# Adapter normalisation, then a shared expert and top-two routed expert feed-forward

A Trainium2 kernel in raw Bass, and a series of changes to it. Each change is traced through the code, then its result is given.

Five engine programs run side by side and are ordered only by semaphores. A static loop over s from FIRST to NS normalises pairs of batches, gates them, scatters their rows into xs_d by expert and runs the shared expert through gemm1 and gemm2. A second loop over NX = 39 tiles of 256 rows gathers rows, runs the routed experts with expert_gemm1 and expert_gemm2, and adds the results into the output. The weights arrive as 18 units: load_shared, for units 0 and 1, or load_stage fills one of two stage slots, and unit_sums, unit_bound, unit_scale, unit_high and unit_low turn each unit into two fp16 halves in wreg. Positions in the tile loop are chunks, 4n + c, and late(n, c, d) decides at which chunk an engine handles a unit from EARLY on.

## The inputs

The reference program's inputs, by name, type and shape:

~~~text
x: float32 [16, 256, 256]
itok_B_0_6: int32 [16]
L0_cond_down_w: float32 [8, 256, 128]
L0_cond_down_b: float32 [8, 128]
L0_cond_up_w: float32 [8, 128, 256]
L0_cond_up_b: float32 [8, 256]
L0_cond_ln_g: float32 [8, 256]
L0_cond_ln_b: float32 [8, 256]
L0_ffn_gate_w: float32 [256, 8]
L0_ffn_gate_b: float32 [8]
L0_ffn_sh_w1: float32 [256, 1024]
L0_ffn_sh_b1: float32 [1024]
L0_ffn_sh_w2: float32 [1024, 256]
L0_ffn_sh_b2: float32 [256]
L0_ffn_ew1: float32 [8, 256, 1024]
L0_ffn_eb1: float32 [8, 1024]
L0_ffn_ew2: float32 [8, 1024, 256]
L0_ffn_eb2: float32 [8, 256]
~~~

## The kernel

This version passes the check below. Parts that the changes do not touch are left out, as marked.

~~~python
import itertools
from contextlib import ExitStack
import concourse.bass as bass
from concourse import mybir
F32 = mybir.dt.float32
F16 = mybir.dt.float16
I32 = mybir.dt.int32
U32 = mybir.dt.uint32
ALU = mybir.AluOpType
ACT = mybir.ActivationFunctionType
AX = mybir.AxisListType
B, S, D = 16, 256, 256
NE, I = 8, 1024
P = 128
NP = B // 2
TS = 256
NF = 2 * B * S // TS
NX = NF - 1 + NE
CAP = B * S + TS
ROWS = NE * CAP + TS
RH = 2 * D + 8
EXPMASK = 0x7F800000
TINY = 1e-30
NOWHERE = 1 << 20
NM = NE + 4
FIRST = -7
NS = 4 * NP
def base(p):
    return 7 * p // 2 + FIRST
def at(s, o):
    return [p for p in range(NP) if s - base(p) == o]
UNITS = [(NE, 0), (NE, 1)] + [(e, m) for e in range(NE) for m in range(2)]
NU = len(UNITS)
EARLY = 4
START = [-6, -2, 24, 27]
PACE = 8
def early(s, d):
    return [u for u in range(EARLY) if s == START[u] + d]
def late(n, c, d):
    return [u for u in range(EARLY, NU) if 4 * n + c - PACE * (u - EARLY) == d]
def adaln_moe(nc, x, xt, ids, wpack, vecs, gnb, gate_w, gate_b, w1, w2, b1, b2, out):
    ctx = ExitStack()
    with ctx:
        def sb(name, shape, dt):
            return ctx.enter_context(nc.sbuf_tensor(name, shape, dt))
        def sem(name):
            return ctx.enter_context(nc.semaphore(name))
        xs_d = nc.dram_tensor("xs_rows", (ROWS, RH // 2), I32, kind="Internal").ap()
        wreg = sb("wreg", [P, NE * 4096], F32)
        hf = sb("hf", [P, 4, 512], F32)
        hh = sb("hh", [P, 2, 4096], F16)
        hl = sb("hl", [P, 2, 4096], F16)
        stage = sb("stage", [P, 2, 2048], F32)
        xT16 = sb("xT16", [P, 3, 2048], F16)
        b2w = sb("b2w", [P, 2, 2, D], F32)
        b2t = sb("b2t", [P, 3, D], F32)
        b2s = sb("b2s", [P, D], F32)
        prm = sb("prm", [P, NE + 1, 16], F32)
        prme = sb("prme", [P, 3, 16], F32)
        ident = sb("ident", [P, P], F32)
        b1t = sb("b1t", [P, NE + 1, 8], F32)
        mxa = sb("mxa", [P, NM], F32)
        sm = sb("sm", [P, 20], F32)
        xgm = sb("xgm", [P, 6, 2, 4], F32)
        wsel = sb("wsel", [P, 4, 3, 2], F32)
        etab = sb("etab", [1, 4 * NX + NE], I32)
        we = wreg[:, :].bitcast(F16)
        weu = we.rearrange("p (e m h n) -> p e m h n", e=NE, m=2, h=2)
        wsh = weu[:, NE - 1, :, :, :]
        def carve(first, end, *sizes):
            ends = list(itertools.accumulate(sizes, initial=first))
            assert ends[-1] <= end, (ends[-1], end)
            return [wreg[:, a:a + n] for a, n in zip(ends, sizes)]
        SLOT = [4096 * i for i in range(NE + 1)]
# ... lines 75 to 89 left out
        gwh = gwh_.bitcast(F16).rearrange("p (k n) -> p k n", k=2)
        idt = idt_[0:1, :].bitcast(I32)
        ups = ups_.rearrange("p (s d) -> p s d", s=3)
        gbs = gbs_.rearrange("p (s q d) -> p s q d", s=4, q=2)
# ... lines 94 to 99 left out
        MQ = MQ_.rearrange("p (r i q e) -> p r i q e", r=2, q=2, e=NE)
        PQ = PQ_.rearrange("p (i q e) -> p i q e", q=2, e=NE)
        pos = pos_.bitcast(I32).rearrange("p (r i q) -> p r i q", r=3, q=2)
        rw = rw_.rearrange("p (k i) -> p k i", i=4)
        xr = xr_.bitcast(F16).rearrange("p (r i n) -> p r i n", r=3, n=RH)
        acc = acc_.rearrange("p (r i d) -> p r i d", r=6, d=D)
        zpad = zpad_.bitcast(F16).rearrange("p (j n) -> p j n", j=2)
        ltri = ltri_[0:1, :].rearrange("p (a b) -> p a b", b=NE)
        t0 = t0_[0:1, :].rearrange("p (k e) -> p k e", e=NE)
# ... lines 109 to 111 left out
        H = [ctx.enter_context(nc.psum_tensor(f"H{i}", [P, 512], F32)) for i in range(4)]
        Y = [ctx.enter_context(nc.psum_tensor(f"Y{i}", [P, 512], F32)) for i in range(2)]
        U = ctx.enter_context(nc.psum_tensor("U", [P, 512], F32))
        Z = ctx.enter_context(nc.psum_tensor("Z", [P, 512], F32))
        XS, XI, XM = sm[:, 0:1], sm[:, 1:2], sm[:, 2:3]
        HI_, TMP, WI, HB = sm[:, 3:4], sm[:, 4:5], sm[:, 5:6], sm[:, 6:7]
        XN, GM, TMP2 = sm[:, 7:8], sm[:, 8:9], sm[:, 9:10]
        small_max = sm[0:NM, 10:11]
        GS, GI, LS = sm[:, 11:12], sm[:, 14:15], sm[:, 15:16]
        M = H[3]
        LG = M[:, 0:64].rearrange("p (i n) -> p i n", i=4)
        RANK = M[:, 64:96].rearrange("p (i e) -> p i e", e=NE)
        COUNT = M[:, 96:104]
        def bound(u):
            return (M if u < 2 else U)[:, 0:P]
        def part(u):
            return sm[:, 16 + u % 2:17 + u % 2]
        def scale_of(u):
            return sm[:, 12 + u % 2:13 + u % 2]
        def unit_dst(u):
            ex, m = UNITS[u]
            return wsh[:, m, :, :] if ex == NE else weu[:, ex, m, :, :]
        def xT16_of(p):
            return xT16[:, p % 3, :].rearrange("p (a t) -> p a t", a=4)
        def xTe_of(n):
            return xT16[:, (0, 0, 2)[n % 3], (n % 3 == 1) * 1024:(n % 3 == 1) * 1024 + 1024].rearrange("p (a t) -> p a t", a=4)
# ... lines 138 to 140 left out
        def yo_of(n):
            return (hhw, hlw)[n % 2]
        def acc_of(b):
            return acc[:, b // 2 % 6, 2 * (b % 2):2 * (b % 2) + 2, :]
        def yb_of(b):
            return yb[:, b // 2 % 2, b % 2, :]
        def bc(ap, shape):
            return ap.broadcast_to(shape)
# ... lines 149 to 173 left out
        def scattered(eng):
            for i in range(3):
                eng.wait_ge(d_row[i], 16 * 8 * len(range(i, NP, 3)))
        def stored(eng):
            for i in range(6):
                eng.wait_ge(d_out[i], 32 * len(range(i, NP, 6)))
# ... lines 180 to 185 left out
        def sync_program(sp):
            def load_x(b):
                if b >= 12:
                    sp.wait_ge(d_out[b // 2 % 6], 32)
                sp.dma_start(acc_of(b), x[b].rearrange("(j p) d -> p j d", p=P)).then_inc(d_x[b % 12], 16)
            def load_xT(b):
                if b >= 3:
                    sp.wait_ge(p_z, b - 2)
                sp.dma_start(xT[:, b % 3, :], xt[b].rearrange("p k n -> p (k n)")).then_inc(d_xT[b % 3], 16)
            def load_adapter(b):
# ... lines 196 to 199 left out
                sp.dma_start(wpk[:, b % 3, :], wpack[bass.ds(r, 1), :, :].rearrange("a p n -> p (a n)")).then_inc(d_wp[b % 3], 16)
                sp.dma_start(ups[:, b % 3, :], vecs[bass.ds(r, 1), 0:D].broadcast_to([P, D])).then_inc(d_up[b % 3], 16)
            def load_gb(b):
                if b >= 4:
                    sp.wait_ge(q_xn, b - 3)
                r = sp.value_load(idt[0:1, b:b + 1], min_val=0, max_val=NE - 1)
                sp.dma_start(gbs[:, b % 4, :, :].rearrange("p q d -> p (q d)"), vecs[bass.ds(r, 1), D:3 * D].broadcast_to([P, 2 * D])).then_inc(d_gb[b % 4], 16)
            def turn_rows(p):
                sp.wait_ge(v_xl, p + 1)
                if p >= 3:
                    sp.wait_ge(p_h, 8 * (p - 2))
                    sp.wait_ge(p_lg, p - 2)
                for i in range(4):
                    sp.dma_start_transpose(xT16_of(p)[:, :, i * P:(i + 1) * P], xr[:, p % 3, i, 0:2 * D]).then_inc(d_tr[p % 3], 16)
            def load_stage(u):
                if u >= 2:
                    sp.wait_ge(v_low, u - 1)
                src, dst = stage_source(u)
                sp.dma_start(dst, src).then_inc(d_st[u % 2], 16)
            def store_out(b):
                sp.wait_ge(v_acc, b + 1)
                sp.dma_start(out[b].rearrange("(j p) d -> p j d", p=P), acc_of(b)).then_inc(d_out[b // 2 % 6], 16)
            def pad(e):
                r = sp.value_load(etab[0:1, 4 * NX + e:4 * NX + e + 1], min_val=0, max_val=ROWS - TS)
                sp.dma_start(xs_d[bass.ds(r, TS), :].rearrange("(j p) n -> p j n", p=P), zpad[:, :, :].bitcast(I32)).then_inc(d_pad, 16)
            def load_rows(n):
                if n == 0:
                    scattered(sp)
                    sp.wait_ge(d_pad, 16 * (NE + 1))
                if n < 3:
                    sp.wait_ge(p_h, 8 * (NP - 1))
                    sp.wait_ge(p_lg, NP - 1)
                else:
                    sp.wait_ge(pe_h, 4 * (n - 2))
                r = sp.value_load(etab[0:1, NX + n:NX + n + 1], min_val=0, max_val=ROWS - TS)
                sp.dma_start_transpose(xTe_of(n), xs_d[bass.ds(r, TS), 0:D].bitcast(F16)).then_inc(d_xe[n % 3], 16)
                if n >= 6:
                    sp.wait_ge(d_add, 32 * (n - 5))
                sp.dma_start(xgm[:, n % 6, :, :], xs_d[bass.ds(r, TS), D:RH // 2].bitcast(F32).rearrange("(j p) d -> p j d", p=P)).then_inc(d_me[n % 6], 16)
                if n >= 3:
                    sp.wait_ge(q_b2, 3 * (n - 2))
                e = sp.value_load(etab[0:1, n:n + 1], min_val=0, max_val=NE - 1)
                sp.dma_start(b2t[:, n % 3, :], b2[bass.ds(e, 1), :].broadcast_to([P, D])).then_inc(d_b2[n % 3], 16)
            sp.dma_start(idt[:, :], ids.rearrange("(a b) -> a b", a=1)).then_inc(d_ids, 16)
            load_xT(0)
# ... lines 245 to 255 left out
            load_x(3)
            for s in range(FIRST, NS):
                for p in at(s, -2):
                    if p >= 2:
                        load_x(2 * p)
                        load_x(2 * p + 1)
                    for b in range(max(3, 2 * p), 2 * p + 2):
                        load_xT(b)
                        load_adapter(b)
                for p in at(s, -1):
                    if p:
                        load_gb(2 * p)
                        load_gb(2 * p + 1)
                for p in at(s, 6):
                    turn_rows(p)
                if s >= 6 and s % 2 == 0:
                    store_out((s - 6) // 2)
                for u in range(2, EARLY):
                    if s == START[u] - 1:
                        load_stage(u)
                if s == 0:
                    sp.wait_ge(v_zpad, 1)
                    sp.dma_start(xs_d[NE * CAP:ROWS, :].rearrange("(j p) n -> p j n", p=P), zpad[:, :, :].bitcast(I32)).then_inc(d_pad, 16)
                    sp.dma_start(b2s[:, :], b2[NE:NE + 1, :].broadcast_to([P, D])).then_inc(d_b2s, 16)
                if s == 26:
                    sp.wait_ge(v_ptab, 1)
                    for e in range(NE):
                        pad(e)
                if s == 27:
                    sp.wait_ge(v_etab, 1)
                if s == 30:
                    for n in range(2):
                        load_rows(n)
            load_stage(EARLY)
            for b in range(B - 3, B):
                store_out(b)
            for n in range(NX + 1):
                if n + 2 < NX:
                    load_rows(n + 2)
                for c in range(4):
                    for u in late(n, c, -8):
                        load_stage(u)
            sp.wait_ge(d_add, 32 * NX)
        def gpsimd_program(pool):
            pool.memset(ident[:, :], 0.0).then_inc(q_set, 1)
            pool.memset(ones[:, :], 1.0).then_inc(q_set, 1)
            pool.memset(onesf[:, :], 1.0).then_inc(q_set, 1)
            pool.memset(half[:, :], -0.5).then_inc(q_set, 1)
            pool.wait_ge(q_set, 4)
            pool.affine_select(out=ident[:, :], in_=ident[:, :], compare_op=ALU.not_equal, fill=1.0, base=0,
                               pattern=[[-1, P]], channel_multiplier=1).then_inc(q_ident, 1)
            pool.affine_select(out=tri[:, :], in_=ones[:, :], compare_op=ALU.is_gt, fill=0.0, base=0,
                               pattern=[[1, P]], channel_multiplier=-1).then_inc(q_tri, 1)
            pool.iota(t3_[:, 0:NX].bitcast(I32), pattern=[[1, NX]], base=0, channel_multiplier=0).then_inc(q_iota, 1)
            def xb(b):
                pool.wait_ge(d_up[b % 3], 16 * (b // 3 + 1))
                pool.wait_ge(d_x[b % 12], 16 * (b // 12 + 1))
                if b >= 4:
                    pool.wait_ge(v_xl, b // 2 - 1)
# ... lines 315 to 318 left out
            def root(p):
                pool.wait_ge(v_var, p + 1)
                pool.tensor_tensor(rs[:, p % 2, 1, :], rs[:, p % 2, 0, :], half[:, :], ALU.pow).then_inc(q_root, 1)
# ... lines 322 to 325 left out
            def residual(b):
                pool.wait_ge(q_xn, b + 1)
                pool.tensor_tensor(acc_of(b), acc_of(b), yb_of(b).rearrange("p (j d) -> p j d", j=2), ALU.add).then_inc(q_acc, 1)
            def tokens(p):
                if p >= 3:
                    pool.wait_ge(d_row[p % 3], 16 * 8 * (p // 3))
                pool.iota(xr[:, p % 3, :, 2 * D + 6:RH].bitcast(I32), pattern=[[P, 4], [0, 1]], base=512 * p, channel_multiplier=1).then_inc(q_tok, 1)
            def scatter(p, i):
                pool.wait_ge(v_pos, p + 1)
# ... lines 335 to 337 left out
                for q in range(2):
                    pool.indirect_dma_start(xs_d, bass.IndirectOffsetOnAxis(pos[:, p % 3, i, q:q + 1], 0), xr[:, p % 3, i, :].bitcast(I32), None).then_inc(d_row[p % 3], 16)
            for s in range(FIRST, NS):
                for p in at(s, 11):
                    scatter(p, 2)
# ... lines 343 to 359 left out
            def weigh_bias(n):
# ... lines 361 to 364 left out
                for j in range(2):
                    pool.tensor_scalar(b2w[:, n % 2, j, :], b2t[:, n % 3, :], wsel[:, n % 4, 0, j:j + 1], None, ALU.mult).then_inc(q_b2, 1)
                pool.wait_ge(q_b2, 3 * n + 2)
                pool.wait_ge(ae_b2, 2 * n + 2)
                pool.tensor_tensor(b2w[:, n % 2, :, :], b2w[:, n % 2, :, :], b2f[:, :, :], ALU.add).then_inc(q_b2, 1)
            def add_rows(n):
# ... lines 371 to 373 left out
                for j in range(2):
                    pool.indirect_dma_start(out_rows, bass.IndirectOffsetOnAxis(xgm[:, n % 6, j, 3:4].bitcast(I32), 0), yo_of(n)[:, j, :],
                                            None, bounds_check=B * S - 1, oob_is_err=False, compute_op=ALU.add).then_inc(d_add, 16)
            weigh_bias(0)
# ... lines 378 to 382 left out
        def scalar_program(act):
            def load_shared(m):
                src, dst = stage_source(m)
                act.dma_start(dst, src).then_inc(d_st[m], 16)
            for dst, src in ((gnb_t[:, :], gnb.rearrange("t e (a c) -> (t e a) c", c=32)),
                             (b1t[:, :, :], b1),
                             (gw[:, :, :], gate_w.rearrange("(k p) e -> p k e", p=P)),
                             (gb[:, :], gate_b.rearrange("(a e) -> a e", a=1).broadcast_to([P, NE]))):
                act.dma_start(dst, src, allow_slow_non_contiguous=True).then_inc(d_small, 16)
            load_shared(0)
# ... lines 393 to 410 left out
            def exps(p):
                act.wait_ge(v_sc, p + 1)
                act.activation(EX[:, p % 2, :, :], EX[:, p % 2, :, :], ACT.Exp).then_inc(a_ex, 1)
            def unit_out_free(u):
                ex, m = UNITS[u]
                if m == 0 and ex == 2:
# ... lines 417 to 419 left out
                    act.wait_ge(v_etab, 1)
                    act.wait_ge(d_pad, 16 * (NE + 1))
                    scattered(act)
                if m == 0 and ex == 4:
# ... lines 424 to 426 left out
            def unit_sums(u):
                unit_out_free(u)
                act.wait_ge(d_st[u % 2], 16 * (u // 2 + 1))
                if u >= 2:
                    act.wait_ge(p_sum, u - 1)
                act.activation(unit_dst(u)[:, 0, :], stage[:, u % 2, :], ACT.Abs, accum_out=part(u)).then_inc(a_sum, 1)
            def unit_high(u):
                act.wait_ge(a_sum, u + 1)
                act.wait_ge(v_scale, u + 1)
                act.activation(unit_dst(u)[:, 0, :], stage[:, u % 2, :], ACT.Copy, scale=scale_of(u)).then_inc(a_high, 1)
            def gelu(t, c):
                g = 8 * t + c
                pr = prm[:, NE, :]
                act.wait_ge(p_h, g + 1)
                act.wait_ge(v_scale, 1)
                if g >= 4:
                    act.wait_ge(v_lo, (g - 4) // 2 + 1)
                act.activation(hf[:, g % 4, :], H[g % 3][:, :], ACT.Gelu_apprx_tanh, bias=pr[:, c:c + 1], scale=pr[:, 8:9]).then_inc(a_g, 1)
            def high_h(t, q):
                pr = prm[:, NE, :]
                g = 8 * t + 2 * q
                act.wait_ge(a_g, g + 2)
                if t >= 2:
                    act.wait_ge(p_y, 2 * (t - 1))
                act.activation(hh[:, t % 2, q * 1024:(q + 1) * 1024], hf[:, g % 4:g % 4 + 2, :].rearrange("p a n -> p (a n)"), ACT.Copy, scale=pr[:, 9:10]).then_inc(a_hh, 1)
            for s in range(FIRST, NS):
                t, q = s // 4, s % 4
                if s >= 0:
# ... lines 455 to 465 left out
                for p in at(s, 4):
                    norm(p)
                for u in early(s, 3):
                    unit_high(u)
                if s == FIRST + 1:
                    load_shared(1)
                for u in early(s, 0):
                    unit_sums(u)
            def gelu_tile(n, c):
                pr = prme[:, n % 3, :]
                act.wait_ge(pe_h, 4 * n + c + 1)
                if c == 0:
                    if n >= 3:
                        act.wait_ge(v_yo, n - 2)
                    e = act.value_load(etab[0:1, n:n + 1], min_val=0, max_val=NE - 1)
                    act.activation(pr[:, 0:12], prm[:, bass.ds(e, 1), 0:12].rearrange("p a n -> p (a n)"), ACT.Copy).then_inc(ae_prm, 1)
                    act.wait_ge(ae_prm, n + 1)
                if n:
                    act.wait_ge(ve_lo, 4 * (n - 1) + c + 1)
                else:
                    act.wait_ge(v_lo, 4 * NP)
                for half in range(2):
                    ch = 2 * c + half
                    act.activation(hf[:, c, half * 256:(half + 1) * 256], H[c][:, half * 256:(half + 1) * 256],
                                   ACT.Gelu_apprx_tanh, bias=pr[:, ch:ch + 1], scale=pr[:, 8:9]).then_inc(ae_g, 1)
            def first_bias(n):
                act.wait_ge(v_sel, n + 1)
                if n:
                    act.wait_ge(q_b2, 3 * n)
                else:
                    act.wait_ge(d_b2s, 16)
                for j in range(2):
                    act.activation(b2f[:, j, :], b2s[:, :], ACT.Copy, scale=wsel[:, n % 4, 2, j:j + 1]).then_inc(ae_b2, 1)
            for n in range(NX):
                for c in range(4):
                    gelu_tile(n, c)
                    if c == 1 and n:
                        first_bias(n - 1)
                    for u in late(n, c, 4):
                        unit_high(u)
                    for u in late(n, c, 0):
                        unit_sums(u)
            first_bias(NX - 1)
        def vector_program(dve):
            own = itertools.count(1)
            def pow2(src, inverse, scale, tmp=TMP):
                dve.tensor_scalar(tmp.bitcast(I32), src.bitcast(I32), EXPMASK, None, ALU.bitwise_and).then_inc(v_own, 1)
                dve.wait_ge(v_own, next(own))
                dve.tensor_scalar(inverse, tmp, TINY, 2.0 ** -14, ALU.max, ALU.mult).then_inc(v_own, 1)
                dve.wait_ge(v_own, next(own))
                return dve.reciprocal(scale, inverse)
            dve.memset(zpad[:, :, :], 0.0).then_inc(v_own, 1)
            dve.wait_ge(v_own, next(own))
            dve.memset(zpad[:, :, 2 * D + 6:RH].bitcast(I32), NOWHERE).then_inc(v_zpad, 1)
            dve.memset(Mp[:, :, :, :], 0.0).then_inc(v_own, 1)
            next(own)
            dve.memset(mxs[:, NE + 1:NE + 3], 0.0).then_inc(v_own, 1)
# ... lines 523 to 533 left out
            dve.wait_ge(q_iota, 1)
            dve.tensor_copy(k_iota[:, :], t3_[:, 0:NX].bitcast(I32)).then_inc(v_own, 1)
            dve.wait_ge(v_own, next(own))
            dve.tensor_copy(prm[:, :, 11:12], k_iota[:, 0:NE + 1].unsqueeze(2)).then_inc(v_own, 1)
# ... lines 538 to 550 left out
            def gate_halves():
                pow2(mxa[:, NE + 3:NE + 4], GI, GS, TMP2).then_inc(v_own, 1)
                dve.wait_ge(v_own, next(own))
                dve.tensor_scalar(LS, GI, XI, None, ALU.mult).then_inc(v_own, 1)
                next(own)
                dve.tensor_scalar(gwh[:, :, 0:NE], gw[:, :, :], GS, None, ALU.mult).then_inc(v_own, 1)
                dve.wait_ge(v_own, next(own))
                dve.scalar_tensor_tensor(gwh[:, :, NE:2 * NE], gw[:, :, :], GS, gwh[:, :, 0:NE], ALU.mult, ALU.subtract).then_inc(v_gate, 1)
            def constants():
                dve.tensor_scalar(base16[:, :, :], bc(k_iota[0:1, 0:NE].unsqueeze(1), [1, 4, NE]), float(CAP), None, ALU.mult).then_inc(v_own, 1)
                next(own)
                dve.tensor_scalar(e_iota[0:1, :], k_iota[0:1, 0:NE], float(CAP), None, ALU.mult).then_inc(v_own, 1)
                next(own)
                dve.tensor_scalar(j_iota[0:1, :], k_iota[0:1, 0:16], float(TS), None, ALU.mult).then_inc(v_own, 1)
                dve.wait_ge(v_own, next(own))
                dve.tensor_tensor(ltri, bc(k_iota[0:1, 0:NE].unsqueeze(2), [1, NE, NE]), bc(k_iota[0:1, 0:NE].unsqueeze(1), [1, NE, NE]),
                                  ALU.is_ge).then_inc(v_const, 1)
            def unit_scale(u):
                ex, m = UNITS[u]
                pr = prm[:, ex, :]
                dve.wait_ge(p_sum, u + 1)
                dve.tensor_reduce(GM, bound(u), AX.X, ALU.max).then_inc(v_own, 1)
                dve.wait_ge(v_own, next(own))
                pow2(GM, WI, scale_of(u)).then_inc(v_own, 1)
                dve.wait_ge(v_own, next(own))
                if m == 0:
                    dve.tensor_scalar(pr[:, 8:9], WI, XI, None, ALU.mult).then_inc(v_own, 1)
                    next(own)
                    dve.tensor_scalar(HB, GM, XN, mxa[:, ex:ex + 1], ALU.mult, ALU.add).then_inc(v_own, 1)
                    dve.wait_ge(v_own, next(own))
                    pow2(HB, HI_, pr[:, 9:10], TMP2).then_inc(v_scale, 1)
                else:
                    dve.tensor_scalar(pr[:, 10:11], WI, HI_, None, ALU.mult).then_inc(v_scale, 1)
                dve.wait_ge(v_scale, u + 1)
            def unit_low(u):
                dve.wait_ge(a_high, u + 1)
                dve.scalar_tensor_tensor(unit_dst(u)[:, 1, :], stage[:, u % 2, :], scale_of(u), unit_dst(u)[:, 0, :],
                                         ALU.mult, ALU.subtract).then_inc(v_low, 1)
            def statistics(b):
                dve.wait_ge(p_up, b + 1)
                dve.wait_ge(q_xb, b + 1)
                y = yb_of(b)
                dve.tensor_tensor(y, U[:, :], y, ALU.add).then_inc(v_y, 1)
                dve.wait_ge(v_y, b + 1)
                for j in range(2):
                    dve.bn_stats(st[:, 2 * (b % 2) + j, :], y[:, j * D:(j + 1) * D]).then_inc(v_own, 1)
                    n = next(own)
                dve.wait_ge(v_own, n)
                for j in range(2):
                    dve.bn_aggr(mv[:, b // 2 % 2, 2 * (b % 2) + j, :], st[:, 2 * (b % 2) + j, :]).then_inc(v_own, 1)
                    n = next(own)
                return n
            def variances(p, n):
                dve.wait_ge(v_own, n)
                dve.tensor_scalar(rs[:, p % 2, 0, :], mv[:, p % 2, :, 1], 1e-5, None, ALU.add).then_inc(v_var, 1)
# ... lines 606 to 624 left out
            def choose(p):
                r = p % 2
                L = Lg[:, r, :, :]
# ... lines 628 to 684 left out
            def tables():
                dve.wait_ge(p_cnt, 1)
                dve.wait_ge(v_const, 1)
                cnt, tiles, cum, delta, n8 = (t0[:, k, :] for k in range(5))
                dve.tensor_copy(cnt, COUNT[0:1, :]).then_inc(v_own, 1)
                dve.wait_ge(v_own, next(own))
                dve.tensor_tensor(etab[0:1, 4 * NX:], cnt, e_iota[0:1, :], ALU.add).then_inc(v_ptab, 1)
                dve.tensor_tensor(ge, bc(cnt.unsqueeze(2), [1, NE, 16]), bc(j_iota[0:1, :].unsqueeze(1), [1, NE, 16]), ALU.is_gt).then_inc(v_own, 1)
                dve.wait_ge(v_own, next(own))
                dve.reduce_sum(tiles, ge, AX.X).then_inc(v_own, 1)
                dve.wait_ge(v_own, next(own))
                dve.tensor_tensor(ltri, ltri, bc(tiles.unsqueeze(1), [1, NE, NE]), ALU.mult).then_inc(v_own, 1)
                next(own)
                dve.tensor_scalar(delta, tiles, -float(TS), float(CAP), ALU.mult, ALU.add).then_inc(v_own, 1)
                dve.wait_ge(v_own, next(own))
                dve.reduce_sum(cum, ltri, AX.X).then_inc(v_own, 1)
                dve.wait_ge(v_own, next(own))
                shp = [1, NX, NE]
                dve.tensor_tensor(tg, bc(k_iota[0:1, :].unsqueeze(2), shp), bc(cum.unsqueeze(1), shp), ALU.is_ge).then_inc(v_own, 1)
                dve.wait_ge(v_own, next(own))
                dve.reduce_sum(t3[:, 0, :], tg, AX.X).then_inc(v_own, 1)
                dve.wait_ge(v_own, next(own))
                dve.tensor_tensor(tg, tg, bc(delta.unsqueeze(1), shp), ALU.mult).then_inc(v_own, 1)
                next(own)
                dve.tensor_scalar(etab[0:1, 0:NX], t3[:, 0, :], float(NE - 1), None, ALU.min).then_inc(v_own, 1)
                dve.wait_ge(v_own, next(own))
                dve.reduce_sum(t3[:, 1, :], tg, AX.X).then_inc(v_own, 1)
                next(own)
                dve.tensor_scalar(etab[0:1, 2 * NX:3 * NX], t3[:, 0, :], float(NE - 1), 8192.0, ALU.min, ALU.mult).then_inc(v_own, 1)
                dve.wait_ge(v_own, next(own))
                dve.scalar_tensor_tensor(t3[:, 1, :], k_iota[0:1, :], float(TS), t3[:, 1, :], ALU.mult, ALU.add).then_inc(v_own, 1)
                next(own)
                dve.tensor_scalar(t3[:, 0, :], t3[:, 0, :], float(NE - 1), 2.0, ALU.min, ALU.mult).then_inc(v_own, 1)
                dve.wait_ge(v_own, next(own))
                dve.tensor_scalar(etab[0:1, 3 * NX:4 * NX], t3[:, 0, :], 4.0, None, ALU.add).then_inc(v_own, 1)
                dve.wait_ge(v_own, next(own))
                dve.tensor_scalar(etab[0:1, NX:2 * NX], t3[:, 1, :], float(NE * CAP), None, ALU.min).then_inc(v_etab, 1)
            def low_h(t, q):
                pr = prm[:, NE, :]
                g = 8 * t + 2 * q
                dve.wait_ge(a_hh, 4 * t + q + 1)
                if t >= 2:
                    dve.wait_ge(p_y, 2 * (t - 1))
                dve.scalar_tensor_tensor(hl[:, t % 2, q * 1024:(q + 1) * 1024], hf[:, g % 4:g % 4 + 2, :].rearrange("p a n -> p (a n)"), pr[:, 9:10],
                                         hh[:, t % 2, q * 1024:(q + 1) * 1024], ALU.mult, ALU.subtract).then_inc(v_lo, 1)
            def shared_rows(b):
                pr = prm[:, NE, :]
                dve.wait_ge(p_y, b + 1)
                dve.wait_ge(q_acc, b + 1)
                a = acc_of(b).rearrange("p j d -> p (j d)")
                dve.scalar_tensor_tensor(a, Y[b % 2][:, :], pr[:, 10:11], a, ALU.mult, ALU.add).then_inc(v_acc, 1)
            for s in range(FIRST, NS):
                t, q = s // 4, s % 4
                if s >= 6 and s % 2 == 0:
                    shared_rows((s - 6) // 2)
                for p in at(s, 6):
                    low_rows(p)
                for p in at(s, 4):
                    roots(p)
                for p in at(s, 5):
                    gain(2 * p)
                    gain(2 * p + 1)
                for p in at(s, 10):
                    place(p)
                    weigh(p)
                for p in at(s, 8):
                    choose(p)
                for p in at(s, 2):
                    statistics(2 * p)
                for p in at(s, 3):
                    variances(p, statistics(2 * p + 1))
                if s == 28:
                    tables()
                if s == -1:
                    gate_halves()
                    constants()
                for u in early(s, 4 if s < 4 else 3):
                    unit_low(u)
                for u in early(s, 2):
                    unit_scale(u)
                if s >= 0:
                    low_h(t, q)
            def split_h(n, c):
                pr = prme[:, n % 3, :]
                dst = slice(c * 512, (c + 1) * 512)
                if n >= 2:
                    dve.wait_ge(pe_y, n - 1)
                else:
                    dve.wait_ge(p_y, B - 2 + 2 * n)
                dve.wait_ge(ae_g, 8 * n + 2 * c + 2)
                dve.tensor_scalar(hh[:, n % 2, dst], hf[:, c, :], pr[:, 9:10], None, ALU.mult).then_inc(v_own, 1)
                dve.wait_ge(v_own, next(own))
                dve.scalar_tensor_tensor(hl[:, n % 2, dst], hf[:, c, :], pr[:, 9:10], hh[:, n % 2, dst],
                                         ALU.mult, ALU.subtract).then_inc(ve_lo, 1)
            def select(n):
                pr, w, m = prme[:, n % 3, :], wsel[:, n % 4, :, :], xgm[:, n % 6, :, :]
                dve.wait_ge(d_me[n % 6], 16 * (n // 6 + 1))
                dve.wait_ge(ae_prm, n + 1)
                if n >= 4:
                    dve.wait_ge(q_b2, 3 * (n - 3))
                    dve.wait_ge(v_yo, n - 3)
                dve.tensor_scalar(w[:, 2, :], m[:, :, 2], pr[:, 11:12], None, ALU.is_equal).then_inc(v_own, 1)
                next(own)
                dve.scalar_tensor_tensor(w[:, 0, :], m[:, :, 2], pr[:, 11:12], m[:, :, 0], ALU.is_equal, ALU.mult).then_inc(v_own, 1)
                dve.wait_ge(v_own, next(own))
                dve.tensor_tensor(w[:, 0, :], w[:, 0, :], m[:, :, 1], ALU.add).then_inc(v_sel, 1)
                dve.wait_ge(v_sel, n + 1)
                dve.tensor_scalar(w[:, 1, :], w[:, 0, :], pr[:, 10:11], None, ALU.mult).then_inc(v_own, 1)
                dve.wait_ge(v_own, next(own))
            def evacuate(n):
                dve.wait_ge(pe_y, n + 1)
                dve.wait_ge(q_b2, 3 * n + 3)
                if n >= 2:
                    dve.wait_ge(d_add, 32 * (n - 1))
                for j in range(2):
                    t = dve.scalar_tensor_tensor(yo_of(n)[:, j, :], Y[n % 2][:, j * D:(j + 1) * D], wsel[:, n % 4, 1, j:j + 1],
                                                 b2w[:, n % 2, j, :], ALU.mult, ALU.add)
                t.then_inc(v_yo, 1)
            for n in range(NX + 1):
                if n < NX:
                    for c in range(4):
                        split_h(n, c)
                        for u in late(n, c, 6):
                            unit_low(u)
                        for u in late(n, c, 4):
                            unit_scale(u)
                        if n == 0 and c == 0:
                            shared_rows(B - 3)
                        if n == 0 and c == 3:
                            shared_rows(B - 2)
                            shared_rows(B - 1)
                    select(n)
                if n >= 1:
                    evacuate(n - 1)
        def tensor_program(pe):
            pe.wait_ge(v_mxs, 1)
            pe.wait_ge(q_ident, 1)
            pe.matmul(U[0:NM, 0:P], mxs[:, :], ident[:, :], start=True, stop=True).then_inc(p_mxr, 1)
            pe.wait_ge(v_mxd, 1)
            pe.wait_ge(q_set, 4)
            pe.matmul(U[:, 128:128 + NM], onesf[0:NM, :], mxd[0:NM, :], start=True, stop=True).then_inc(p_mxb, 1)
            def unit_bound(u):
                pe.wait_ge(a_sum, u + 1)
                if u:
                    pe.wait_ge(v_scale, u)
                if u == 2:
                    pe.wait_ge(v_y, B)
                pe.matmul(bound(u), part(u).broadcast_to([P, P]), ident[:, :], start=True, stop=True).then_inc(p_sum, 1)
            def down(b):
                pe.wait_ge(d_wp[b % 3], 16 * (b // 3 + 1))
# ... lines 835 to 841 left out
            def up(b):
                pe.wait_ge(a_z, b + 1)
                if b:
                    pe.wait_ge(v_y, b)
                else:
                    pe.wait_ge(v_xs, 1)
                for j in range(2):
                    t = pe.matmul(U[:, j * D:(j + 1) * D], zT[:, b % 2, j * P:(j + 1) * P], wpk[:, b % 3, 256:512], start=True, stop=True)
                t.then_inc(p_up, 1)
            def logits(p):
                pe.wait_ge(d_tr[p % 3], 16 * 4 * (p // 3 + 1))
                pe.wait_ge(v_gate, 1)
                if p:
                    pe.wait_ge(v_pos, p)
                else:
                    pe.wait_ge(v_scale, 2)
                xp = xT16_of(p)
# ... lines 859 to 864 left out
            def rank(p):
                r = p % 2
                pe.wait_ge(v_M, p + 1)
                pe.wait_ge(v_const, 1)
                pe.wait_ge(v_L, p + 1)
                if p == 0:
                    pe.wait_ge(q_tri, 1)
                pe.matmul(RANK, ones[0:1, :], base16, start=True, stop=False)
                pe.matmul(RANK, tri[:, :], Mp[:, r, 3:7, :], start=False, stop=False)
                for k in range(3):
                    pe.matmul(RANK, ones[:, :], Mp[:, r, k:k + 4, :], start=False, stop=False)
                t = pe.matmul(RANK, ones[:, :], bc(Mp[:, r, 7:8, :], [P, 4, NE]), start=False, stop=True)
                t.then_inc(p_rank, 1)
            def total():
                pe.wait_ge(v_pos, NP)
                pe.matmul(COUNT, ones[:, :], Mp[:, NP % 2, 7, :], start=True, stop=True).then_inc(p_cnt, 1)
            def gemm1(t, c):
                g = 8 * t + c
                if c == 0:
                    pe.wait_ge(d_tr[t % 3], 16 * 4 * (t // 3 + 1))
                    if t == 0:
                        pe.wait_ge(v_low, 1)
                if g >= 3:
                    pe.wait_ge(a_g, g - 2)
                xp = xT16_of(t)
                for n, (k, h, a) in enumerate((k, h, a) for k in range(2) for h, a in ((0, 0), (0, 2), (1, 0))):
                    m = pe.matmul(H[g % 3][:, :], wsh[:, 0, h, k * 1024 + c * P:k * 1024 + c * P + P], xp[:, a + k, :], start=n == 0, stop=n == 5)
                m.then_inc(p_h, 1)
            def gemm2(t, j):
                pe.wait_ge(v_lo, 4 * t + 4)
                b = 2 * t + j // 2
                if j % 2 == 0 and b >= 2:
                    pe.wait_ge(v_acc, b - 1)
                if t == 0 and j == 0:
                    pe.wait_ge(v_low, 2)
                for c in range(8):
                    for n, (hx, h) in enumerate(((hh, 0), (hh, 1), (hl, 0))):
                        m = pe.matmul(Y[b % 2][:, j % 2 * D:(j % 2 + 1) * D], hx[:, t % 2, c * 512 + j * P:c * 512 + (j + 1) * P],
                                      wsh[:, 1, h, c * D:(c + 1) * D], start=c == 0 and n == 0, stop=c == 7 and n == 2)
                if j % 2:
                    m.then_inc(p_y, 1)
            for s in range(FIRST, NS):
                t, q = s // 4, s % 4
                if s >= 0:
                    gemm1(t, 2 * q)
                    gemm1(t, 2 * q + 1)
                for p in at(s, 9):
                    rank(p)
                for p in at(s, 7):
                    logits(p)
                for p in at(s, 1):
                    up(2 * p)
                    down(2 * p + 1)
                for p in at(s, 2):
                    up(2 * p + 1)
                for p in at(s, 0):
                    down(2 * p)
                for u in early(s, 1 if s < 4 else 2):
                    unit_bound(u)
                if s == 28:
                    total()
                if s >= 4:
                    gemm2(t - 1, q)
            def expert_gemm1(n, e):
                pe.wait_ge(d_xe[n % 3], 16 * (n // 3 + 1))
                xp = xTe_of(n)
                for c in range(4):
                    if n:
                        pe.wait_ge(ae_g, 8 * (n - 1) + 2 * c + 2)
                    else:
                        pe.wait_ge(a_g, 8 * NP)
                    for half in range(2):
                        col = (2 * c + half) * P
                        for i, (k, h, a) in enumerate((k, h, a) for k in range(2) for h, a in ((0, 0), (0, 2), (1, 0))):
                            m = pe.matmul(H[c][:, half * 256:(half + 1) * 256], we[:, bass.ds(e + h * 2048 + k * 1024 + col, P)],
                                          xp[:, a + k, :], start=i == 0, stop=i == 5)
                    m.then_inc(pe_h, 1)
                    for u in late(n, c, 3):
                        unit_bound(u)
            def expert_gemm2(n, e):
                pe.wait_ge(ve_lo, 4 * n + 4)
                if n >= 2:
                    pe.wait_ge(v_yo, n - 1)
                else:
                    pe.wait_ge(v_acc, B - 1 + n)
                for j in range(2):
                    for c in range(8):
                        for i, (hx, h) in enumerate(((hh, 0), (hh, 1), (hl, 0))):
                            m = pe.matmul(Y[n % 2][:, j * D:(j + 1) * D], hx[:, n % 2, c * 256 + j * P:c * 256 + (j + 1) * P],
                                          we[:, bass.ds(e + 4096 + h * 2048 + c * D, D)], start=c == 0 and i == 0, stop=c == 7 and i == 2)
                m.then_inc(pe_y, 1)
            pe.wait_ge(v_etab, 1)
            slot = None
            for n in range(NX + 1):
                before = slot
                if n < NX:
# ... lines 961 to 964 left out
                if n == 0:
                    for j in range(4):
                        gemm2(NP - 1, j)
                else:
                    expert_gemm2(n - 1, before)
        block = ctx.enter_context(nc.Block())
# ... lines 971 to 975 left out
def kernel(**inputs):
# ... lines 977 to 981 left out
    lay = {
# ... lines 983 to 992 left out
        "b1": np.concatenate([g["L0_ffn_eb1"], g["L0_ffn_sh_b1"][None]]).reshape(NE + 1, I // P, P).transpose(2, 0, 1),
        "b2": np.concatenate([g["L0_ffn_eb2"], g["L0_ffn_sh_b2"][None]]),
    }
    nc = bacc.Bacc("TRN2", target_bir_lowering=False, num_devices=1)
    arrays, args = {}, []
    for name, a in lay.items():
        arrays[f"in_{name}"] = np.ascontiguousarray(a)
        args.append(nc.dram_tensor(f"in_{name}", a.shape, mybir.dt.from_np(a.dtype), kind="ExternalInput").ap())
    args.append(nc.dram_tensor("out_y", (B, S, D), F32, kind="ExternalOutput").ap())
# ... lines 1002 to 1005 left out
~~~

## The check

Each version is built for the chip and then run in the instruction-level simulator with its race detector on. The run must end, and the outputs must be finite and agree with the reference within bounds. A version can fail by a data race (a PSUM bank conflict among them), a semaphore race, a deadlock, NaN or inf, wrong values, a read of memory that it has not written, or a refusal by the build. The simulator fills memory that was never written with NaN and refuses most reads of bytes that still belong to an earlier tile.

## Change 1, to the kernel above

~~~diff
--- before.py
+++ after.py
@@ -33,7 +33,7 @@
 NU = len(UNITS)
 EARLY = 4
 START = [-6, -2, 24, 27]
-PACE = 8
+PACE = 6
 def early(s, d):
     return [u for u in range(EARLY) if s == START[u] + d]
 def late(n, c, d):
@@ -287,6 +287,7 @@
                     for n in range(2):
                         load_rows(n)
             load_stage(EARLY)
+            load_stage(EARLY + 1)
             for b in range(B - 3, B):
                 store_out(b)
             for n in range(NX + 1):
@@ -501,7 +502,7 @@
                     gelu_tile(n, c)
                     if c == 1 and n:
                         first_bias(n - 1)
-                    for u in late(n, c, 4):
+                    for u in late(n, c, 5):
                         unit_high(u)
                     for u in late(n, c, 0):
                         unit_sums(u)
@@ -908,6 +909,8 @@
                 if s >= 0:
                     gemm1(t, 2 * q)
                     gemm1(t, 2 * q + 1)
+                if s >= 4:
+                    gemm2(t - 1, q)
                 for p in at(s, 9):
                     rank(p)
                 for p in at(s, 7):
@@ -923,8 +926,6 @@
                     unit_bound(u)
                 if s == 28:
                     total()
-                if s >= 4:
-                    gemm2(t - 1, q)
             def expert_gemm1(n, e):
                 pe.wait_ge(d_xe[n % 3], 16 * (n // 3 + 1))
                 xp = xTe_of(n)
@@ -939,7 +940,7 @@
                             m = pe.matmul(H[c][:, half * 256:(half + 1) * 256], we[:, bass.ds(e + h * 2048 + k * 1024 + col, P)],
                                           xp[:, a + k, :], start=i == 0, stop=i == 5)
                     m.then_inc(pe_h, 1)
-                    for u in late(n, c, 3):
+                    for u in late(n, c, 4):
                         unit_bound(u)
             def expert_gemm2(n, e):
                 pe.wait_ge(ve_lo, 4 * n + 4)
~~~

The change sets PACE to 6, adds load_stage(EARLY + 1) before the tile loop, places late unit_bound and unit_high one chunk later, and moves gemm2 forward in each step. Two things are to be checked: whether load_stage runs once per unit, in order, with its v_low wait reachable, and whether the waits among unit_bound, unit_scale, unit_high and unit_low form no cycle across engines.

With `PACE = 6` and k = 6(u-4), counting chunks as 4n+c, `late(n, c, -8)` places loads at k-8: -8 and -2 for units 4 and 5, which no trip visits, then 4 for unit 6 through 70 for unit 17. The two explicit calls supply units 4 and 5, so each loads once, in order. `load_stage(5)` needs `unit_low(3)`, from vector step 30. In the loop `load_stage(u)` needs `unit_low(u - 2)`, at chunk k-6 in tile n or n+1, whose rows `load_rows` has already issued.

`unit_sums` runs at scalar chunk k, `unit_bound` and then `unit_scale` at k+4, `unit_high` at k+5, `unit_low` at k+6; `unit_bound(u)` also needs `unit_scale(u - 1)` at k-2. PE chunk x needs scalar x-4, scalar x needs PE x and vector x-4, and vector x needs scalar x; `pe_h` rises before `unit_bound`. Each of these waits points to an earlier chunk, or in the same chunk from vector to scalar or PE, or from scalar to PE, so no cycle forms. `unit_low(u)` stands at 6(u-4)+6, not later than the 8(u-4)+6 before the change, so no unit is finished at a later chunk, and `unit_out_free(u)` still stands ahead of the first write to `unit_dst(u)`. The moved `gemm2` needs `low_h` and `shared_rows` only from vector steps before its own.

Verdict: it passes the check.

Result: the version passed the check.

## Change 2, on top of change 1

~~~diff
--- before.py
+++ after.py
@@ -502,7 +502,7 @@
                     gelu_tile(n, c)
                     if c == 1 and n:
                         first_bias(n - 1)
-                    for u in late(n, c, 5):
+                    for u in late(n, c, 4):
                         unit_high(u)
                     for u in late(n, c, 0):
                         unit_sums(u)
@@ -940,7 +940,7 @@
                             m = pe.matmul(H[c][:, half * 256:(half + 1) * 256], we[:, bass.ds(e + h * 2048 + k * 1024 + col, P)],
                                           xp[:, a + k, :], start=i == 0, stop=i == 5)
                     m.then_inc(pe_h, 1)
-                    for u in late(n, c, 4):
+                    for u in late(n, c, 3):
                         unit_bound(u)
             def expert_gemm2(n, e):
                 pe.wait_ge(ve_lo, 4 * n + 4)
~~~

The change moves the late unit_high and unit_bound calls one chunk earlier, to offsets 4 and 3, with PACE still 6. Two things are to be checked: whether unit_high's v_scale wait is met by a unit_scale that needs no later scalar work, and whether unit_bound overwrites U only after the previous unit's unit_scale has read it.

With k = 6(u-4), `unit_high(u)` now stands in scalar chunk k+4, behind that chunk's `gelu_tile`, and waits for `v_scale` at u+1. `unit_scale(u)` stands in vector chunk k+4, behind a `split_h` that needs the two `ae_g` increments of the same chunk, which scalar issues before `unit_high`. Since k+4 is even, `first_bias` at c == 1 never stands between. `unit_scale(u)` also needs `p_sum` from `unit_bound(u)` at PE chunk k+3, which needs `a_sum` from scalar chunk k. No later scalar work is asked for.

`unit_bound(u)` writes `U[:, 0:P]` for every late u, and the Trainium skill's page "PSUM — Partial Sum Buffer" says engines sharing a bank need a semaphore between them. `pe.wait_ge(v_scale, u)` is that semaphore. Each `unit_scale` raises `v_scale` once, in its last instruction, after `v_own` has confirmed the `tensor_reduce` that reads `bound(u)`. `unit_scale(u - 1)` stands at vector chunk k-2, or step 29 for u = 4, so the matmul waits for the read and the wait is met.

Verdict: it passes the check.

Result: the version passed the check.

## Change 3, to the kernel above

~~~diff
--- before.py
+++ after.py
@@ -939,7 +939,7 @@
                             m = pe.matmul(H[c][:, half * 256:(half + 1) * 256], we[:, bass.ds(e + h * 2048 + k * 1024 + col, P)],
                                           xp[:, a + k, :], start=i == 0, stop=i == 5)
                     m.then_inc(pe_h, 1)
-                    for u in late(n, c, 3):
+                    for u in late(n, c, 4):
                         unit_bound(u)
             def expert_gemm2(n, e):
                 pe.wait_ge(ve_lo, 4 * n + 4)
~~~

The change issues each late unit_bound one chunk later in expert_gemm1, at offset 4 instead of 3. Two things are to be checked: whether unit_scale's p_sum wait, at the same offset, is met by PE work that needs nothing later in the vector program, and whether PE reaches each unit_bound before any tile that needs that unit's v_low.

For unit u = 4+i, `late(n, c, 4)` holds at n = 2i+1, c = 0. There `unit_bound(u)` follows PE's matmuls and `unit_scale(u)` follows `split_h`. `unit_bound(u)` waits for `unit_sums(u)` in scalar chunk (2i, 0) and for `unit_scale(u - 1)`, eight chunks back, or in step 29 for u = 4. PE first passes `expert_gemm2` of tile 2i-1, which needs `split_h(2i-1, 3)` and `evacuate(2i-3)`, or for i = 1 `shared_rows(B - 1)` in vector chunk (0, 3) in place of the latter; for i = 0 it passes the last `gemm2` calls, whose latest need is `shared_rows(B - 3)` in vector chunk (0, 0). All precede vector chunk (2i+1, 0), so `p_sum` is raised.

`unit_low(u)` stands at chunk (2i+1, 2), behind a `split_h` that waits for `ae_g` at 8n+6. `gelu_tile(n, 2)` raises that only after `pe_h` reaches 4n+3. With either offset, PE therefore finishes chunk (2i+1, 2) before `v_low` can count unit u. In the passing kernel, any tile waiting for that count already comes later than this chunk, and `unit_bound(u)` at (2i+1, 0) is two chunks ahead of it.

Verdict: it passes the check.

Result: the version passed the check.
